# A change to a kernel

A Trainium2 kernel in Tile for eight cores. Each change is traced through the code before it is run; then its result is given, and at the end why.

## The reference

~~~python
import numpy as np
import jax
import jax.numpy as jnp
def _softmax(x, axis=-1):
    return jax.nn.softmax(x, axis=axis)
def _gelu(x):
    return jax.nn.gelu(x, approximate=True)
def _silu(x):
    return jax.nn.silu(x)
def _sigmoid(x):
    return jax.nn.sigmoid(x)
def _layernorm(x, axis=-1, eps=1e-05):
    m = jnp.mean(x, axis=axis, keepdims=True)
    v = jnp.var(x, axis=axis, keepdims=True)
    return (x - m) / jnp.sqrt(v + eps)
def _scatter_add(tgt, idx, src, axis=0):
    return tgt.at[idx].add(src)
def _segment_sum(src, seg, n):
    return jax.ops.segment_sum(src, seg, n)
kernel_name = 'mk_adj_ffn_d1_adj_r2_e1c5f3'
def setup_float32(seed: int=0):
    np.random.seed(seed)
    _w = jnp.asarray
    def _rec_inputs():
        import jax
        import jax.numpy as jnp
        _gk = jax.random.key(0)
        x = -0.0002928 + 1 * jax.random.normal(jax.random.fold_in(_gk, 1), (4096, 256), jnp.float32)
        _w = (1.0 + jnp.arange(4096, dtype=jnp.float32)) ** (-0.5)
        _w = _w / _w.mean()
        _pij = jnp.clip(0.000976562 * _w[:, None] * _w[None, :], 0.0, 1.0)
        _a = jax.random.uniform(jax.random.fold_in(_gk, 2), (4096, 4096)) < _pij
        _a = jnp.logical_or(_a, jnp.eye(4096, dtype=bool))
        _af = _a.astype(jnp.float32)
        _af = _af * jax.random.uniform(jax.random.fold_in(_gk, 3), (4096, 4096), jnp.float32, 0.05, 1)
        adj = _af
        return (x, adj)
    x, adj = _rec_inputs()
    def _L0_gnn_setup():
        import jax, jax.numpy as jnp
        import numpy as np
        N = 4096
        IN_C = 256
        OUT_C = 256
        key = jax.random.key(0)
        k1, k2, k3 = jax.random.split(key, 3)
        x = jax.random.normal(k1, (N, IN_C), dtype=jnp.float32)
        adj = jax.random.uniform(k2, (N, N), dtype=jnp.float32)
        w = jax.random.uniform(k3, (IN_C, OUT_C), dtype=jnp.float32)
        return {'x': x, 'adj': adj, 'w': w}
    _L0_gnn_all = _L0_gnn_setup()
    _L0_gnn_in = {k: v for k, v in _L0_gnn_all.items() if k in ('w',)}
    del _L0_gnn_all
    def _L0_ffn_setup():
        import jax, jax.numpy as jnp
        import numpy as np
        B, S, H, E, K = (8, 2048, 256, 8, 2)
        key = jax.random.key(0)
        ks = jax.random.split(key, 7)
        s_h = 1.0 / np.sqrt(H)
        s_2h = 1.0 / np.sqrt(2 * H)
        return {'x': jax.random.normal(ks[0], (B, S, H), dtype=jnp.float32), 'gate_w': jax.random.uniform(ks[1], (H, E), minval=-s_h, maxval=s_h, dtype=jnp.float32), 'gate_b': jax.random.uniform(ks[2], (E,), minval=-s_h, maxval=s_h, dtype=jnp.float32), 'w1': jax.random.uniform(ks[3], (E, H, 2 * H), minval=-s_h, maxval=s_h, dtype=jnp.float32), 'b1': jax.random.uniform(ks[4], (E, 2 * H), minval=-s_h, maxval=s_h, dtype=jnp.float32), 'w2': jax.random.uniform(ks[5], (E, 2 * H, H), minval=-s_2h, maxval=s_2h, dtype=jnp.float32), 'b2': jax.random.uniform(ks[6], (E, H), minval=-s_2h, maxval=s_2h, dtype=jnp.float32)}
    _L0_ffn_all = _L0_ffn_setup()
    _L0_ffn_in = {k: v for k, v in _L0_ffn_all.items() if k in ('gate_w', 'gate_b', 'w1', 'b1', 'w2', 'b2')}
    del _L0_ffn_all
    return {'x': x, 'adj': adj, 'L0_gnn_w': _L0_gnn_in['w'], 'L0_ffn_gate_w': _L0_ffn_in['gate_w'], 'L0_ffn_gate_b': _L0_ffn_in['gate_b'], 'L0_ffn_w1': _L0_ffn_in['w1'], 'L0_ffn_b1': _L0_ffn_in['b1'], 'L0_ffn_w2': _L0_ffn_in['w2'], 'L0_ffn_b2': _L0_ffn_in['b2']}
def reference_float32(x, adj, L0_gnn_w, L0_ffn_gate_w, L0_ffn_gate_b, L0_ffn_w1, L0_ffn_b1, L0_ffn_w2, L0_ffn_b2):
    import jax
    import jax.numpy as jnp
    def _L0_gnn_ref(x, adj, w):
        import jax, jax.numpy as jnp
        import numpy as np
        N = 4096
        IN_C = 256
        OUT_C = 256
        A = adj + jnp.eye(adj.shape[0], dtype=adj.dtype)
        deg = jnp.sum(A, axis=1)
        d_inv_sqrt = jax.lax.rsqrt(deg)
        A_hat = A * d_inv_sqrt[:, None] * d_inv_sqrt[None, :]
        mm_1 = A_hat @ x
        return jax.nn.elu(mm_1 @ w)
    def _L0_ffn_ref(x, gate_w, gate_b, w1, b1, w2, b2):
        import jax, jax.numpy as jnp
        import numpy as np
        B, S, H, E, K = (8, 2048, 256, 8, 2)
        logits = jnp.einsum('bsh,he->bse', x, gate_w) + gate_b
        topk_vals, topk_idx = jax.lax.top_k(logits, K)
        topk_weights = jax.nn.softmax(topk_vals, axis=-1)
        mask = jax.nn.one_hot(topk_idx, E, dtype=topk_weights.dtype)
        weights = jnp.einsum('bske,bsk->bse', mask, topk_weights)
        h = jax.nn.relu(jnp.einsum('bsh,ehf->bsef', x, w1) + b1)
        expert_out = jnp.einsum('bsef,efh->bseh', h, w2) + b2
        return jnp.einsum('bseh,bse->bsh', expert_out, weights)
    x = x + _L0_gnn_ref(_layernorm(x, axis=-1), adj, L0_gnn_w)
    x = x + _L0_ffn_ref(_layernorm(x, axis=-1)[None], L0_ffn_gate_w, L0_ffn_gate_b, L0_ffn_w1, L0_ffn_b1, L0_ffn_w2, L0_ffn_b2)[0]
    return x
_drawn_inputs = setup_float32
def setup_float32(seed=0):
    import zlib
    import numpy as np
    out = dict(_drawn_inputs(seed))
    spreads = {}
    factors = {'L0_ffn_gate_b': 3.717, 'L0_ffn_b1': 8.0, 'L0_ffn_b2': 7.128}
    for name, (base, spread) in spreads.items():
        noise = np.random.default_rng([zlib.crc32(name.encode()), seed]).standard_normal(out[name].shape)
        drawn = base * np.exp(spread * noise) if base else spread * noise
        out[name] = jnp.asarray(drawn.astype(out[name].dtype))
    for name, factor in factors.items():
        out[name] = (out[name] * factor).astype(out[name].dtype)
    return out
def setup_inputs():
    return {k: jnp.asarray(v).astype(jnp.bfloat16) for k, v in setup_float32(0).items()}
def reference(**inputs):
    out = reference_float32(**{k: v.astype(jnp.float32) for k, v in inputs.items()})
    return jax.tree.map(lambda v: v.astype(jnp.bfloat16), out)
~~~

## The kernel

This version passes the check below.

~~~python
from concourse import bass, mybir
from concourse.libnrt import (
    PhysicalAddress,
    get_dma_mask_from_physical,
    logical_to_physical_core_id,
)
from concourse.masks import make_identity
F32 = mybir.dt.float32
BF = mybir.dt.bfloat16
U32 = mybir.dt.uint32
ACT = mybir.ActivationFunctionType
ALU = mybir.AluOpType
AX = mybir.AxisListType
NCORES = 8
P = 128
N = 4096
ROWS = N // NCORES
NT = ROWS // P
C = 256
E = 8
F = 512
NF = F // P
EPS = 1e-5
def input_shard_spec():
    return {"adj": (("core_a", "core_b", "hbm"), None)}
def kernel(tc, ins, outs):
    nc = tc.nc
    x, adj, out = ins["x"], ins["adj"], outs[0]
    groups = [list(range(NCORES))]
    ET = mybir.EngineType
    with (
        tc.sbuf_pool(name="sb", bufs=1) as sb,
        tc.sbuf_pool(name="wk", bufs=2) as wk,
        tc.psum_pool(name="psa", bufs=4) as pa_,
        tc.psum_pool(name="psb", bufs=4) as pb_,
    ):
        nc.scalar.preload_act_table_set("natural_log_exp_and_others")
        HW = ROWS // 2
        TH = NT // 2
        pid_g = nc.gpsimd.partition_id()
        xo = sb.tile([P, NT, C], BF, name="xo")
        nc.gpsimd.dma_start(out=xo[:], in_=x[bass.ds(pid_g * ROWS, ROWS), :].rearrange("(t p) c -> p t c", p=P))
        identb = sb.tile([P, P], BF, name="identb")
        make_identity(nc, identb[:])
        identf = sb.tile([P, P], F32, name="identf")
        epsc = sb.tile([P, 1], F32, name="epsc")
        nc.vector.memset(epsc[:], EPS)
        CH = 1024
        NCH = N // CH
        nb = CH // P
        a = sb.tile([P, NT, N], BF, name="a")
        xa = sb.tile([P, NCORES, NT, C], BF, name="xa")
        xr = x.rearrange("(r t p) c -> p r t c", t=NT, p=P)
        wg = sb.tile([P, 2, C], BF, name="wg")
        gw = sb.tile([P, 2, E], BF, name="gw")
        gb = sb.tile([1, E], BF, name="gb")
        b1r = sb.tile([E * NF, P], BF, name="b1r")
        b2 = sb.tile([E, C], BF, name="b2")
        w1 = sb.tile([P, E, 2, F], BF, name="w1")
        w2 = sb.tile([P, E, NF, C], BF, name="w2")
        def behind(load, ins_):
            if ins_ is not None:
                tc.add_manual_dep(
                    load.ins, ins_.ins.name,
                    mybir.DependencyInfo(mybir.DependencyClass.Sync, mybir.DependencyReason.DATA),
                    reason="keep the DMA queues short for the exchange",
                )
        def load_a(q, after=None):
            t, c = divmod(q, NCH)
            behind(nc.sync.dma_start(out=a[:, t, c * CH:(c + 1) * CH], in_=adj[t * P:(t + 1) * P, c * CH:(c + 1) * CH]), after)
        def load_x(g, t, after=None):
            behind(nc.sync.dma_start(out=xa[:, 4 * g:4 * g + 4, t, :], in_=xr[:, 4 * g:4 * g + 4, t, :]), after)
        def load_small():
            nc.sync.dma_start(out=wg[:], in_=ins["L0_gnn_w"].rearrange("(k p) c -> p k c", p=P))
            nc.sync.dma_start(out=gw[:], in_=ins["L0_ffn_gate_w"].rearrange("(k p) e -> p k e", p=P))
            nc.sync.dma_start(out=gb[:], in_=ins["L0_ffn_gate_b"].rearrange("(o e) -> o e", o=1))
            nc.sync.dma_start(out=b1r[:], in_=ins["L0_ffn_b1"].rearrange("e (f p) -> (e f) p", p=P))
            nc.sync.dma_start(out=b2[:], in_=ins["L0_ffn_b2"][:, :])
        def load_w(after):
            for g in range(4):
                behind(nc.sync.dma_start(
                    out=w1[:, 2 * g:2 * g + 2, :, :],
                    in_=ins["L0_ffn_w1"][2 * g:2 * g + 2].rearrange("e (k p) f -> p e k f", p=P),
                ), after)
                nc.sync.dma_start(
                    out=w2[:, 2 * g:2 * g + 2, :, :],
                    in_=ins["L0_ffn_w2"][2 * g:2 * g + 2].rearrange("e (k p) c -> p e k c", p=P),
                )
        mv = sb.tile([P, NT, 2], F32, name="mv")
        ve = sb.tile([P, NT], F32, name="ve")
        def stats(hf):
            for t in range(hf * TH, (hf + 1) * TH):
                st = wk.tile([P, 6], F32, name="st")
                nc.vector.bn_stats(out=st[:], in_=xo[:, t, :])
                nc.vector.bn_aggr(out=mv[:, t, :], in_=st[:])
            sl = slice(hf * TH, (hf + 1) * TH)
            nc.vector.tensor_scalar(out=ve[:, sl], in0=mv[:, sl, 1], scalar1=EPS, scalar2=None, op0=ALU.add)
        at = sb.tile([P, N // P, ROWS], BF, name="at")
        degp = sb.tile([P, NT, NCH], F32, name="degp")
        deg = sb.tile([P, NT], F32, name="deg")
        dinv = sb.tile([P, NT], F32, name="dinv")
        sbo = sb.tile([P, 2, 2, TH], F32, name="sbo")
        yo = sb.tile([P, NT, C], BF, name="yo")
        y = sb.tile([P, N // P, C], BF, name="y")
        rvs = [sb.tile([2 * TH, NCORES, P], F32, name=f"rv{hf}") for hf in range(2)]
        sg = sb.tile([P, 2, NCORES, 2 * TH], F32, name="sg")
        pts = {}
        def rowsum(q):
            t, c = divmod(q, NCH)
            junk = wk.tile([P, CH], BF, name="junk")
            nc.vector.tensor_scalar(
                out=junk[:], in0=a[:, t, c * CH:(c + 1) * CH], scalar1=1.0, scalar2=0.0,
                op0=ALU.mult, op1=ALU.add, accum_out=degp[:, t, c:c + 1],
            )
        def flip(q):
            t, c = divmod(q, NCH)
            pts[q] = pa_.tile([P, nb, P], BF, name="pt", tag="A")
            for k in range(nb):
                nc.tensor.transpose(pts[q][:, k, :], a[:, t, c * CH + k * P:c * CH + (k + 1) * P], identb[:])
        def flipped(q):
            t, c = divmod(q, NCH)
            dst = at[:, c * nb:(c + 1) * nb, t * P:(t + 1) * P]
            if c == 1:
                nc.vector.tensor_copy(dst, pts.pop(q)[:])
            else:
                nc.scalar.activation(dst, pts.pop(q)[:], ACT.Copy)
        sbts = {}
        def scales_a(hf):
            sl = slice(hf * TH, (hf + 1) * TH)
            nc.vector.tensor_reduce(out=deg[:, sl], in_=degp[:, sl, :], axis=AX.X, op=ALU.add)
            q = wk.tile([P, TH], F32, name="q")
            nc.vector.scalar_tensor_tensor(out=q[:], in0=deg[:, sl], scalar=1.0, in1=ve[:, sl], op0=ALU.add, op1=ALU.mult)
            lq = wk.tile([P, TH], F32, name="lq")
            nc.scalar.activation(lq[:], q[:], ACT.Ln)
            nc.scalar.activation(sbo[:, hf, 0, :], lq[:], ACT.Exp, scale=-0.5)
            nc.vector.scalar_tensor_tensor(
                out=sbo[:, hf, 1, :], in0=mv[:, sl, 0], scalar=-1.0, in1=sbo[:, hf, 0, :], op0=ALU.mult, op1=ALU.mult
            )
        def scales_b(cc, hf):
            sbp = pa_.tile([2 * TH, P], F32, name="sbp", tag="A")
            nc.tensor.transpose(sbp[:], sbo[:, hf, :, :].rearrange("p a t -> p (a t)"), identf[:])
            sbt = wk.tile([2 * TH, P], F32, name="sbt")
            done = nc.vector.tensor_copy(sbt[:], sbp[:])
            inc = cc.remote_dma_broadcast_einops(rvs[hf][:], sbt[:], remote_sem=cc.sems[hf], repeat="R p f -> S p R f")
            return inc, done
        def own(hf):
            sl = slice(hf * TH, (hf + 1) * TH)
            for tt in range(TH):
                t = hf * TH + tt
                nc.gpsimd.tensor_scalar(
                    out=yo[:, t, :], in0=xo[:, t, :], scalar1=sbo[:, hf, 0, tt:tt + 1], scalar2=sbo[:, hf, 1, tt:tt + 1],
                    op0=ALU.mult, op1=ALU.add,
                )
            ld = wk.tile([P, TH], F32, name="ld")
            nc.scalar.activation(ld[:], deg[:, sl], ACT.Ln, bias=1.0)
            nc.scalar.activation(dinv[:, sl], ld[:], ACT.Exp, scale=-0.5)
        def spread(hf):
            sgp = pa_.tile([P, NCORES, 2 * TH], F32, name="sgp", tag="A")
            for r in range(NCORES):
                nc.tensor.transpose(sgp[:, r, :], rvs[hf][:, r, :], identf[0:2 * TH, 0:2 * TH])
            nc.vector.tensor_copy(sg[:, hf, :, :], sgp[:])
        def scaled(hf, tt, r, eng=None):
            (eng or nc.vector).tensor_scalar(
                out=y[:, r * NT + hf * TH + tt, :], in0=xa[:, r, hf * TH + tt, :],
                scalar1=sg[:, hf, r, tt:tt + 1], scalar2=sg[:, hf, r, TH + tt:TH + tt + 1],
                op0=ALU.mult, op1=ALU.add,
            )
        ac = [[pb_.tile([P, HW], F32, name=f"ac{half}{k}", tag="B") for k in range(2)] for half in range(2)]
        aggT = sb.tile([P, 2, ROWS], BF, name="aggT")
        JS = [(r, tt) for g in range(2) for tt in range(TH) for r in range(4 * g, 4 * g + 4)]
        def gnn(hf, half, w0, w1_, js):
            for r, tt in js:
                J = r * NT + hf * TH + tt
                for k in range(2):
                    nc.tensor.matmul(
                        ac[half][k][:, w0:w1_], lhsT=y[:, J, k * P:(k + 1) * P],
                        rhs=at[:, J, half * HW + w0:half * HW + w1_],
                        start=(hf == 0 and (r, tt) == JS[0]),
                        stop=(hf == 1 and (r, tt) == JS[-1]),
                    )
        def gnn_own(half):
            for k in range(2):
                for t in range(half * TH, (half + 1) * TH):
                    nc.tensor.matmul(
                        ac[half][k][:, (t - half * TH) * P:(t - half * TH + 1) * P], lhsT=yo[:, t, k * P:(k + 1) * P], rhs=identb[:],
                        start=False, stop=False,
                    )
        def gnn_out(half):
            i0 = half * HW
            nc.vector.tensor_copy(aggT[:, 0, i0:i0 + HW], ac[half][0][:])
            nc.scalar.activation(aggT[:, 1, i0:i0 + HW], ac[half][1][:], ACT.Copy)
        xm1 = sb.tile([P, NT, C], F32, name="xm1")
        h = sb.tile([P, NT, C], F32, name="h")
        acc = sb.tile([P, NT, C], F32, name="acc")
        ob = sb.tile([P, NT, C], BF, name="ob")
        xnT = sb.tile([P, 2, ROWS], BF, name="xnT")
        wt = sb.tile([P, NT, E], F32, name="wt")
        iota8 = sb.tile([P, E], F32, name="iota8")
        ones1 = sb.tile([1, P], BF, name="ones1")
        b1T = sb.tile([P, E * NF], F32, name="b1T")
        gbuf = sb.tile([P, NCORES - 1, NT, C], BF, name="gbuf")
        zs, tmp = {}, {}
        def ep_z(t, pool, tag):
            zs[t] = pool.tile([P, C], F32, name="z", tag=tag)
            for k in range(2):
                nc.tensor.matmul(
                    zs[t][:], lhsT=aggT[:, k, t * P:(t + 1) * P], rhs=wg[:, k, :], start=(k == 0), stop=(k == 1)
                )
            ex = wk.tile([P, C], F32, name="ex")
            nc.scalar.activation(ex[:], zs[t][:], ACT.Exp, scale=dinv[:, t:t + 1])
            m = wk.tile([P, C], F32, name="m")
            nc.vector.scalar_tensor_tensor(
                out=m[:], in0=ex[:], scalar=1.0, in1=xm1[:, t, :], op0=ALU.min, op1=ALU.add
            )
            tmp[t] = m
        def ep_h(t):
            rl = wk.tile([P, C], F32, name="rl")
            nc.scalar.activation(rl[:], zs.pop(t)[:], ACT.Relu, scale=dinv[:, t:t + 1])
            nc.vector.tensor_add(h[:, t, :], tmp.pop(t)[:], rl[:])
            st = wk.tile([P, 6], F32, name="st2")
            nc.vector.bn_stats(out=st[:], in_=h[:, t, :])
            mv2 = wk.tile([P, 2], F32, name="mv2")
            nc.vector.bn_aggr(out=mv2[:], in_=st[:])
            tmp[t] = mv2
        def ep_n(t):
            mv2 = tmp.pop(t)
            rs = wk.tile([P, 1], F32, name="rs")
            nc.scalar.activation(rs[:], mv2[:, 1:2], ACT.Ln, bias=epsc[:])
            rs2 = wk.tile([P, 1], F32, name="rs2")
            nc.scalar.activation(rs2[:], rs[:], ACT.Exp, scale=-0.5)
            xn = wk.tile([P, C], BF, name="xn")
            nc.vector.tensor_scalar(
                out=xn[:], in0=h[:, t, :], scalar1=mv2[:, 0:1], scalar2=rs2[:], op0=ALU.subtract, op1=ALU.mult
            )
            tmp[t] = xn
        def ep_t(t, pool, tag):
            xn = tmp.pop(t)
            px = pool.tile([P, 2, P], BF, name="px", tag=tag)
            for k in range(2):
                nc.tensor.transpose(px[:, k, :], xn[:, k * P:(k + 1) * P], identb[:])
            nc.vector.tensor_copy(xnT[:, :, t * P:(t + 1) * P], px[:])
        def gate_top(ts, pool, tag):
            n = len(ts)
            lg = pool.tile([P, n, E], F32, name="lg", tag=tag)
            for i, t in enumerate(ts):
                for k in range(2):
                    nc.tensor.matmul(
                        lg[:, i, :], lhsT=xnT[:, k, t * P:(t + 1) * P], rhs=gw[:, k, :], start=(k == 0), stop=False
                    )
                nc.tensor.matmul(lg[:, i, :], lhsT=ones1[:], rhs=gb[:], start=False, stop=True)
            ls = wk.tile([P, n, E], F32, name="ls")
            nc.vector.tensor_copy(ls[:], lg[:])
            mx = wk.tile([P, n, E], F32, name="mx")
            ix = wk.tile([P, n, E], U32, name="ix")
            for i in range(n):
                nc.vector.max_with_indices(mx[:, i, :], ix[:, i, :], ls[:, i, :])
            gg = wk.tile([P, 2, n], F32, name="gg")
            dm = wk.tile([P, n], F32, name="dm")
            nc.vector.tensor_sub(dm[:], mx[:, :, 1], mx[:, :, 0])
            e2 = wk.tile([P, n], F32, name="e2")
            nc.scalar.activation(e2[:], dm[:], ACT.Exp)
            ixf = wk.tile([P, 2, n], F32, name="ixf")
            nc.vector.tensor_copy(ixf[:], ix[:, :, 0:2].rearrange("p n j -> p j n"))
            tmp["gate"] = (gg, e2, ixf)
        def gate_w(ts):
            n = len(ts)
            gg, e2, ixf = tmp.pop("gate")
            oh = wk.tile([P, 2, n, E], F32, name="oh")
            nc.vector.tensor_tensor(
                out=oh[:].rearrange("p j n e -> p (j n) e"),
                in0=iota8[:].unsqueeze(1).to_broadcast([P, 2 * n, E]),
                in1=ixf[:].rearrange("p j n -> p (j n)").unsqueeze(2).to_broadcast([P, 2 * n, E]),
                op=ALU.is_equal,
            )
            p1 = wk.tile([P, n], F32, name="p1")
            nc.vector.tensor_scalar(out=p1[:], in0=e2[:], scalar1=1.0, scalar2=None, op0=ALU.add)
            nc.vector.reciprocal(gg[:, 0, :], p1[:])
            nc.vector.tensor_mul(gg[:, 1, :], gg[:, 0, :], e2[:])
            nc.vector.tensor_tensor(
                out=oh[:].rearrange("p j n e -> p (j n) e"), in0=oh[:].rearrange("p j n e -> p (j n) e"),
                in1=gg[:].rearrange("p j n -> p (j n)").unsqueeze(2).to_broadcast([P, 2 * n, E]),
                op=ALU.mult,
            )
            nc.vector.tensor_add(wt[:, ts[0]:ts[0] + n, :], oh[:, 0, :, :], oh[:, 1, :, :])
        def gate_b(ts, pool, tag):
            n = len(ts)
            wp = pool.tile([E, n, P], F32, name="wp", tag=tag)
            for i, t in enumerate(ts):
                nc.tensor.transpose(wp[:, i, :], wt[:, t, :], identf[:])
            wT = wk.tile([E, n, P], BF, name="wT")
            nc.vector.tensor_copy(wT[:], wp[:])
            tmp["wT"] = wT
        def gate_h(ts, base, pool, tag):
            n = len(ts)
            wT = tmp.pop("wT")
            bp = pool.tile([P, n, C], F32, name="bp", tag=tag)
            for i in range(n):
                nc.tensor.matmul(bp[:, i, :], lhsT=wT[:, i, :], rhs=b2[:], start=True, stop=True)
            nc.vector.tensor_add(base[:, ts[0]:ts[0] + n, :], base[:, ts[0]:ts[0] + n, :], bp[:])
        hTs = {}
        def moe_up(ts, e):
            i0, w = ts[0] * P, len(ts) * P
            hT = wk.tile([P, NF, w], BF, name="hT", tag=f"hT{w}")
            hTs[ts[0], e] = hT
            for f in range(NF):
                hp = pa_.tile([P, w], F32, name="hp", tag="A")
                for k in range(2):
                    nc.tensor.matmul(
                        hp[:], lhsT=w1[:, e, k, f * P:(f + 1) * P], rhs=xnT[:, k, i0:i0 + w],
                        start=(k == 0), stop=(k == 1),
                    )
                bias = b1T[:, e * NF + f:e * NF + f + 1]
                if len(ts) == 1 and f == 3:
                    nc.vector.tensor_scalar(out=hT[:, f, :], in0=hp[:], scalar1=bias, scalar2=0.0, op0=ALU.add, op1=ALU.max)
                else:
                    nc.scalar.activation(hT[:, f, :], hp[:], ACT.Relu, bias=bias)
        def moe_down(ts, e):
            hT = hTs.pop((ts[0], e))
            for n, t in enumerate(ts):
                yp = pb_.tile([P, C], F32, name="yp", tag="B")
                for f in range(NF):
                    nc.tensor.matmul(
                        yp[:], lhsT=hT[:, f, n * P:(n + 1) * P], rhs=w2[:, e, f, :],
                        start=(f == 0), stop=(f == NF - 1),
                    )
                src = h if e == 0 else acc
                dst = ob if e == E - 1 else acc
                nc.vector.scalar_tensor_tensor(
                    out=dst[:, t, :], in0=yp[:], scalar=wt[:, t, e:e + 1], in1=src[:, t, :],
                    op0=ALU.mult, op1=ALU.add,
                )
        ORD = {ET.PE, ET.Activation, ET.DVE, ET.Pool, ET.SP}
        with (
            tc.collective(replica_groups=groups, shared_outs=[v[:] for v in rvs], sems=2) as cc,
            tc.manual_schedule(engines=ORD),
        ):
            for q in range(10):
                load_a(q)
            load_x(0, 0)
            load_x(0, 1)
            nc.vector.tensor_copy(identf[:], identb[:])
            for q in range(7):
                rowsum(q)
                flip(q)
                if q > 0:
                    flipped(q - 1)
            stats(0)
            rowsum(7)
            flip(7)
            flipped(6)
            scales_a(0)
            flip(8)
            inc0, gate0 = scales_b(cc, 0)
            load_x(1, 0, after=gate0)
            load_x(1, 1)
            for q in range(10, 16):
                load_a(q)
            for g in range(2):
                for t in range(TH, NT):
                    load_x(g, t)
            load_small()
            flipped(7)
            own(0)
            rowsum(8)
            flip(9)
            flipped(8)
            flipped(9)
            cc.wait_inc(cc.sems[0], inc0, acquire=[rvs[0][:]])
            spread(0)
            def first(n0, n1):
                for n in range(n0, n1):
                    r, tt = JS[n]
                    scaled(0, tt, r, nc.gpsimd if n % 4 == 3 else None)
                    gnn(0, 0, 0, HW, JS[n:n + 1])
            def cross(c):
                gnn(0, 1, 0, HW, [(r, tt) for r in (2 * c, 2 * c + 1) for tt in range(TH)])
            first(0, 8)
            rowsum(9)
            stats(1)
            first(8, 16)
            rowsum(10)
            flip(10)
            gnn_own(0)
            flipped(10)
            for q in (11, 12, 13, 14):
                rowsum(q)
                flip(q)
                flipped(q)
                if q >= 13:
                    cross(q - 13)
            rowsum(15)
            flip(15)
            scales_a(1)
            cross(2)
            inc1, gate1 = scales_b(cc, 1)
            load_w(gate1)
            flipped(15)
            own(1)
            nc.gpsimd.tensor_scalar(out=xm1[:], in0=xo[:], scalar1=-1.0, scalar2=None, op0=ALU.add)
            cc.wait_inc(cc.sems[1], inc1, acquire=[rvs[1][:]])
            gnn_own(1)
            cross(3)
            spread(1)
            for n, (r, tt) in enumerate(JS):
                scaled(1, tt, r)
            for e in range(E):
                nc.gpsimd.memset(iota8[:, e:e + 1], float(e))
            nc.gpsimd.memset(ones1[:], 1.0)
            nc.gpsimd.memset(gbuf[:], 0.0)
            pid_s = nc.sync.partition_id()
            gnn(1, 0, 0, HW, JS)
            gnn_out(0)
            gnn(1, 1, 0, HW, JS[0:3])
            ep_z(0, pa_, "A")
            ep_h(0)
            ep_z(1, pa_, "A")
            ep_n(0)
            ep_h(1)
            gnn(1, 1, 0, HW, JS[3:12])
            b1p = pa_.tile([P, E * NF], BF, name="b1p", tag="A")
            nc.tensor.transpose(b1p[:], b1r[:], identb[0:E * NF, 0:E * NF])
            ep_t(0, pa_, "A")
            ep_n(1)
            nc.vector.tensor_copy(b1T[:], b1p[:])
            gnn(1, 1, 0, HW, JS[12:16])
            ep_t(1, pa_, "A")
            gnn_out(1)
        outr = out.rearrange("(r t p) c -> p r t c", t=NT, p=P)
        parts = [[0, 1], [2], [3]]
        units = [(ts, e) for ts in parts for e in range(E)]
        B = (pb_, "B")
        side = [
            lambda: ep_z(2, *B),
            lambda: ep_h(2),
            lambda: ep_n(2),
            lambda: (ep_z(3, *B), ep_t(2, *B)),
            lambda: ep_h(3),
            lambda: ep_n(3),
            lambda: ep_t(3, *B),
            lambda: gate_b([0, 1], *B),
            lambda: gate_h([0, 1], acc, *B),
            lambda: gate_top([2, 3], *B),
            lambda: gate_w([2, 3]),
            lambda: gate_b([2, 3], *B),
            lambda: gate_h([2, 3], h, *B),
        ]
        def aside():
            job = side.pop(0) if side else None
            if job:
                job()
        MO = {ET.PE, ET.Activation, ET.DVE}
        with tc.collective(replica_groups=groups, shared_outs=[gbuf[:]], sems=len(parts)) as cc:
            with tc.manual_schedule(engines=MO):
                gate_top([0, 1], *B)
                moe_up(*units[0])
                gate_w([0, 1])
            for n, ts in enumerate(parts):
                with tc.manual_schedule(engines=MO):
                    for e in range(E):
                        u = n * E + e
                        if u + 1 < len(units):
                            moe_up(*units[u + 1])
                        aside()
                        moe_down(*units[u])
                        aside()
                t0, t1 = ts[0], ts[-1] + 1
                for arm in tc.SwitchCoreId([ET.Pool], n=128):
                    rank = arm.logical % NCORES
                    base = arm.logical - rank
                    dst_phys = logical_to_physical_core_id(base, arm.node_id_4)
                    if rank == 0:
                        total = 0
                        for r in range(1, NCORES):
                            src = logical_to_physical_core_id(base + r, arm.node_id_4)
                            total += bin(get_dma_mask_from_physical(src, dst_phys)).count("1")
                        cc.wait_entry_barrier(synchronizes=[gbuf[:]])
                        cc.wait_inc(cc.sems[n], total, acquire=[gbuf[:, :, t0:t1, :]])
                    else:
                        pa = PhysicalAddress.from_phys(dst_phys, node_id=arm.node_id_4)
                        cc.remote_dma(
                            gbuf[:, rank - 1, t0:t1, :],
                            ob[:, t0:t1, :],
                            remote_sem=cc.sems[n],
                            pid=pa.pnc,
                            routing_id=pa.rid,
                            dma_engine_mask=get_dma_mask_from_physical(arm.pa.phys, dst_phys),
                        )
                nc.sync.dma_start(
                    out=out[bass.ds(pid_s * ROWS + t0 * P, (t1 - t0) * P), :].rearrange("(t p) c -> p t c", p=P),
                    in_=ob[:, t0:t1, :],
                )
                with tc.If(pid_s == 0):
                    for t in ts:
                        nc.sync.dma_start(out=outr[:, 1:, t, :], in_=gbuf[:, :, t, :])
~~~

## The check

Each version is built for the chip and then run in the instruction-level simulator with its race detector on. The run must end, and the outputs must be finite and agree with the reference within bounds. A version can fail by a data race, a semaphore race, a deadlock, NaN or inf, wrong values, a read of memory that it has not written, or a refusal by the build. The simulator fills memory that was never written with NaN and refuses most reads of bytes that still belong to an earlier tile. Tile gives a tile its slot at its first write; tiles of one tag take their slots in the order in which the code first writes them, while other ready work may be reordered; a deadlock over slots is found when the kernel is built. The race detector takes semaphore waits and drains, with what follows from them, as order. Queue order serves between TensorE's matmuls and transposes, except in the row-tile case below; on another engine it does not order a compute instruction's write after an earlier compute instruction's read, whatever the distance. It also counts as data races, when nothing orders them, two engines on one PSUM bank and 32-partition quadrant, reads included; two matmuls from different row tiles of one tiling mode into one bank and quadrant; and two Pool instructions in which different Q7 cores both read or both write the same 16 partitions, the cores being counted from each operand's start partition. A wait on an engine's compute instruction covers its earlier compute instructions. Most reads of SBUF or PSUM bytes last written under another tensor's name are refused, padding included.

## Change 1, to the kernel above

~~~diff
--- before.py
+++ after.py
@@ -37,9 +37,7 @@
         nc.scalar.preload_act_table_set("natural_log_exp_and_others")
         HW = ROWS // 2
         TH = NT // 2
-        pid_g = nc.gpsimd.partition_id()
         xo = sb.tile([P, NT, C], BF, name="xo")
-        nc.gpsimd.dma_start(out=xo[:], in_=x[bass.ds(pid_g * ROWS, ROWS), :].rearrange("(t p) c -> p t c", p=P))
         identb = sb.tile([P, P], BF, name="identb")
         make_identity(nc, identb[:])
         identf = sb.tile([P, P], F32, name="identf")
@@ -138,11 +136,11 @@
             )
         def scales_b(cc, hf):
             sbp = pa_.tile([2 * TH, P], F32, name="sbp", tag="A")
-            nc.tensor.transpose(sbp[:], sbo[:, hf, :, :].rearrange("p a t -> p (a t)"), identf[:])
+            flip_sb = nc.tensor.transpose(sbp[:], sbo[:, hf, :, :].rearrange("p a t -> p (a t)"), identf[:])
             sbt = wk.tile([2 * TH, P], F32, name="sbt")
-            done = nc.vector.tensor_copy(sbt[:], sbp[:])
+            nc.vector.tensor_copy(sbt[:], sbp[:])
             inc = cc.remote_dma_broadcast_einops(rvs[hf][:], sbt[:], remote_sem=cc.sems[hf], repeat="R p f -> S p R f")
-            return inc, done
+            return inc, flip_sb
         def own(hf):
             sl = slice(hf * TH, (hf + 1) * TH)
             for tt in range(TH):
@@ -159,12 +157,13 @@
             for r in range(NCORES):
                 nc.tensor.transpose(sgp[:, r, :], rvs[hf][:, r, :], identf[0:2 * TH, 0:2 * TH])
             nc.vector.tensor_copy(sg[:, hf, :, :], sgp[:])
-        def scaled(hf, tt, r, eng=None):
-            (eng or nc.vector).tensor_scalar(
-                out=y[:, r * NT + hf * TH + tt, :], in0=xa[:, r, hf * TH + tt, :],
-                scalar1=sg[:, hf, r, tt:tt + 1], scalar2=sg[:, hf, r, TH + tt:TH + tt + 1],
-                op0=ALU.mult, op1=ALU.add,
-            )
+        def scaled(hf, tt, r, eng):
+            o, i = y[:, r * NT + hf * TH + tt, :], xa[:, r, hf * TH + tt, :]
+            sc, bi = sg[:, hf, r, tt:tt + 1], sg[:, hf, r, TH + tt:TH + tt + 1]
+            if eng is nc.scalar:
+                nc.scalar.activation(o, i, ACT.Identity, scale=sc, bias=bi)
+            else:
+                eng.tensor_scalar(out=o, in0=i, scalar1=sc, scalar2=bi, op0=ALU.mult, op1=ALU.add)
         ac = [[pb_.tile([P, HW], F32, name=f"ac{half}{k}", tag="B") for k in range(2)] for half in range(2)]
         aggT = sb.tile([P, 2, ROWS], BF, name="aggT")
         JS = [(r, tt) for g in range(2) for tt in range(TH) for r in range(4 * g, 4 * g + 4)]
@@ -334,21 +333,31 @@
             tc.collective(replica_groups=groups, shared_outs=[v[:] for v in rvs], sems=2) as cc,
             tc.manual_schedule(engines=ORD),
         ):
-            for q in range(10):
+            for q in range(4):
+                load_a(q)
+            pid_s = nc.sync.partition_id()
+            nc.sync.dma_start(out=xo[:], in_=x[bass.ds(pid_s * ROWS, ROWS), :].rearrange("(t p) c -> p t c", p=P))
+            for q in range(4, 10):
                 load_a(q)
             load_x(0, 0)
             load_x(0, 1)
-            nc.vector.tensor_copy(identf[:], identb[:])
-            for q in range(7):
+            for q in range(5):
                 rowsum(q)
                 flip(q)
                 if q > 0:
                     flipped(q - 1)
+                if q == 0:
+                    nc.vector.tensor_copy(identf[:], identb[:])
             stats(0)
+            for q in (5, 6):
+                rowsum(q)
+                flip(q)
+                flipped(q - 1)
             rowsum(7)
             flip(7)
             flipped(6)
             scales_a(0)
+            rowsum(8)
             flip(8)
             inc0, gate0 = scales_b(cc, 0)
             load_x(1, 0, after=gate0)
@@ -361,68 +370,74 @@
             load_small()
             flipped(7)
             own(0)
-            rowsum(8)
+            rowsum(9)
             flip(9)
             flipped(8)
-            flipped(9)
             cc.wait_inc(cc.sems[0], inc0, acquire=[rvs[0][:]])
             spread(0)
             def first(n0, n1):
                 for n in range(n0, n1):
                     r, tt = JS[n]
-                    scaled(0, tt, r, nc.gpsimd if n % 4 == 3 else None)
+                    scaled(0, tt, r, {1: nc.scalar, 3: nc.gpsimd}.get(n % 4, nc.vector))
                     gnn(0, 0, 0, HW, JS[n:n + 1])
             def cross(c):
                 gnn(0, 1, 0, HW, [(r, tt) for r in (2 * c, 2 * c + 1) for tt in range(TH)])
             first(0, 8)
-            rowsum(9)
+            flipped(9)
             stats(1)
-            first(8, 16)
+            first(8, 12)
             rowsum(10)
             flip(10)
+            flipped(10)
+            first(12, 16)
+            rowsum(11)
+            flip(11)
+            flipped(11)
+            rowsum(12)
+            flip(12)
+            flipped(12)
             gnn_own(0)
-            flipped(10)
-            for q in (11, 12, 13, 14):
-                rowsum(q)
-                flip(q)
-                flipped(q)
-                if q >= 13:
-                    cross(q - 13)
+            rowsum(13)
+            flip(13)
+            flipped(13)
+            rowsum(14)
+            flip(14)
+            cross(0)
+            flipped(14)
             rowsum(15)
+            scales_a(1)
             flip(15)
-            scales_a(1)
-            cross(2)
+            flipped(15)
+            cross(1)
             inc1, gate1 = scales_b(cc, 1)
             load_w(gate1)
-            flipped(15)
             own(1)
+            cross(2)
+            cc.wait_inc(cc.sems[1], inc1, acquire=[rvs[1][:]])
+            spread(1)
+            gnn_own(1)
+            for n, (r, tt) in enumerate(JS):
+                scaled(1, tt, r, nc.vector if n % 4 != 1 else nc.scalar)
             nc.gpsimd.tensor_scalar(out=xm1[:], in0=xo[:], scalar1=-1.0, scalar2=None, op0=ALU.add)
-            cc.wait_inc(cc.sems[1], inc1, acquire=[rvs[1][:]])
-            gnn_own(1)
-            cross(3)
-            spread(1)
-            for n, (r, tt) in enumerate(JS):
-                scaled(1, tt, r)
             for e in range(E):
                 nc.gpsimd.memset(iota8[:, e:e + 1], float(e))
             nc.gpsimd.memset(ones1[:], 1.0)
             nc.gpsimd.memset(gbuf[:], 0.0)
-            pid_s = nc.sync.partition_id()
             gnn(1, 0, 0, HW, JS)
             gnn_out(0)
-            gnn(1, 1, 0, HW, JS[0:3])
+            cross(3)
             ep_z(0, pa_, "A")
+            ep_z(1, pa_, "A")
             ep_h(0)
-            ep_z(1, pa_, "A")
+            ep_h(1)
             ep_n(0)
-            ep_h(1)
-            gnn(1, 1, 0, HW, JS[3:12])
+            ep_n(1)
+            gnn(1, 1, 0, HW, JS[0:10])
             b1p = pa_.tile([P, E * NF], BF, name="b1p", tag="A")
             nc.tensor.transpose(b1p[:], b1r[:], identb[0:E * NF, 0:E * NF])
             ep_t(0, pa_, "A")
-            ep_n(1)
             nc.vector.tensor_copy(b1T[:], b1p[:])
-            gnn(1, 1, 0, HW, JS[12:16])
+            gnn(1, 1, 0, HW, JS[10:16])
             ep_t(1, pa_, "A")
             gnn_out(1)
         outr = out.rearrange("(r t p) c -> p r t c", t=NT, p=P)
@@ -430,18 +445,23 @@
         units = [(ts, e) for ts in parts for e in range(E)]
         B = (pb_, "B")
         side = [
+            None,
             lambda: ep_z(2, *B),
             lambda: ep_h(2),
-            lambda: ep_n(2),
-            lambda: (ep_z(3, *B), ep_t(2, *B)),
+            None,
+            lambda: (ep_n(2), ep_z(3, *B)),
             lambda: ep_h(3),
-            lambda: ep_n(3),
+            None,
+            lambda: (ep_t(2, *B), ep_n(3)),
+            None,
+            lambda: gate_b([0, 1], *B),
             lambda: ep_t(3, *B),
-            lambda: gate_b([0, 1], *B),
             lambda: gate_h([0, 1], acc, *B),
             lambda: gate_top([2, 3], *B),
             lambda: gate_w([2, 3]),
+            None,
             lambda: gate_b([2, 3], *B),
+            None,
             lambda: gate_h([2, 3], h, *B),
         ]
         def aside():
@@ -451,8 +471,8 @@
         MO = {ET.PE, ET.Activation, ET.DVE}
         with tc.collective(replica_groups=groups, shared_outs=[gbuf[:]], sems=len(parts)) as cc:
             with tc.manual_schedule(engines=MO):
+                moe_up(*units[0])
                 gate_top([0, 1], *B)
-                moe_up(*units[0])
                 gate_w([0, 1])
             for n, ts in enumerate(parts):
                 with tc.manual_schedule(engines=MO):
~~~

### Trace

1. Hunks in order.
 - Top: `pid_g` and the Pool load of `xo` go; `xo` is loaded later on SP.
 - `scales_b`: returns the TensorE transpose `flip_sb` in place of the DVE copy; tag A tile `sbp`.
 - `scaled`: gains an ACT branch, `ACT.Identity` with `[P,1]` scale and bias; touches `y`, `xa`, `sg`.
 - Main schedule: `pid_s` and the `xo` load after four `load_a`; `identf` copy, `stats`, `rowsum`, `flip`, `flipped`, `cross`, `gnn_own`, `xm1` are reordered; tag A slots and the `ac` banks.
 - Epilogue: `cross(3)` moved, `ep_*` regrouped, the last gnn split 0:10 and 10:16.
 - `side`: jobs regrouped and `None` entries added.
 - First `moe_up` before `gate_top`: tags A, B, hT256.

2. `xo` on SP. `pid_g` has no other printed use. `pid_s = nc.sync.partition_id()` precedes `dma_start(out=xo[:], ...)` on the same engine, and the later uses (`out[bass.ds(pid_s * ROWS...` and `tc.If(pid_s == 0)`) stay on it. Readers of `xo` are `stats`, `own` and `xm1`, all written after the load, so Tile sees each as a read after a write. `identf` is copied at q == 0; its first reader is the transpose in `scales_b(cc, 0)`, later.

3. The gate. Can SP wait on something that waits on SP? `load_x(1, 0, after=gate0)` waits for the transpose of `sbo`, which needs `degp` for q 0..7 and `ve`. SP has by then issued a chunks 0..9 and `xo`. TensorE also does flip(0)..flip(8) first, all within 0..9. For gate1 the needs are chunks 8..15, x groups and rvs[0]; SP issues all of chunks 10..15, the x loads and `load_small` before `load_w`. No cycle. The printed code does not show what `nc.tensor.transpose` returns; its use as `.ins` is taken as for the copy.

4. ACT `scaled`. `sc` and `bi` are fp32 `[P,1]` SBUF columns, in and out bf16 SBUF. The Trainium skill's ScalarE page says an ACTIVATE computes func(scale·in+bias) with per-partition pointer operands, and that identity-type fillers sit in every set, so the value is the same affine. `first` sends n%4 == 1 to ACT and 3 to Pool; each n writes its own `y` block, and the gnn matmul on that block follows. Pool operands start at partition 0 over 128 partitions, so each core keeps its own 16.

5. Tag A slots (4). At flip(8) pt7 and pt8 are open, then `sbp`. `flipped(7)` is written before flip(9), so pt9 makes at most pt8, sbp, pt9 open, and sbp has its copy written already. `flipped(8)` comes next, then sgp with pt9 still open: two. `first(0, 8)` takes no A tile. flipped(9) has c = 1, a DVE copy. Chunks 10..13 are flipped at once; pt14 closes before pt15. Then: sbp, sgp, z0, z1, where `ep_z(0)` and `ep_z(1)` are both open with sgp already copied. No allocation needs a release written later.

6. Does `cross` read `at` before it is filled? `cross(c)` reads columns 256..511 at J of ranks 2c and 2c+1, that is 8c..8c+7, written by flipped(8+c) and flipped(12+c). cross(0) follows flipped(8) and flipped(12); cross(1) follows 9 and 13; cross(2) follows 10 and 14; cross(3) follows 11 and 15. All sources are written first.

7. Accumulation. Half 0: start at `JS[0]`, n = 0 of `first(0, 8)`; `gnn_own(0)` comes later, stop in `gnn(1, 0, ...)`. Half 1: the first matmul is cross(0) at (0,0), the start; then cross(1), cross(2), `gnn_own(1)`, cross(3), JS[0:10], JS[10:16], with stop on JS[15]. Counts: 16 hf-0 blocks, 16 hf-1 blocks, two own blocks. `gnn_own(1)` needs yo of t 2,3 from `own(1)`, which precedes it. `rowsum` runs for 8..15 all before `scales_a(1)`, as does `stats(1)`. The sums are complete.

8. Epilogue buffers with bufs=2. `m` for t 0 and 1 are both live, then both `mv2`, then both `xn`: two of each, never three. `xm1` is written on Pool before `ep_z(0)` reads it. `ep_z(0)` reads aggT columns of half 0, written by `gnn_out(0)`. These close.

9. `side`, run by hand. The list now has 18 entries: 0 None, 1 z2, 2 h2, 3 None, 4 (n2, z3), 5 h3, 6 None, 7 (t2, n3), 8 None, 9 gate_b01, 10 t3, 11 gate_h01, 12 gate_top23, 13 gate_w23, 14 None, 15 gate_b23, 16 None, 17 gate_h23. `job = side.pop(0) if side else None` consumes a None as one call, and each unit u makes two calls: 2u before `moe_down`, 2u+1 after it.
 - u = 0: entries 0, 1. u = 3: 6, 7, so xnT for t = 2 is ready before `moe_up(*units[8])`, emitted in u = 7. u = 5: entries 10, 11; acc of t 0,1 exists since u = 0 and `ob` is made at u = 7, so `gate_h([0, 1], acc)` is in time.
 - u = 6: 12, 13, so `wt` for t = 2 exists before u = 8.
 - u = 7: 14, 15.
 - u = 8: moe_up(9), entry 16 (None), moe_down(8), entry 17.

10. Is entry 17 in time? Unit 8 is `([2], 0)`. In `moe_down`, `src = h if e == 0 else acc`, so it computes acc[:,2] = yp·wt + h[:,2]. Only afterwards does `gate_h([2, 3], h, *B)` do `nc.vector.tensor_add(base[...], base[...], bp[:])` on h[:,2:4]. Nothing reads h[:,2] again: e = 1..7 read acc. Before the change the same job was entry 12, first call of u = 6, ahead of unit 8. Now the weighted b2 term is missing from tile t = 2 on every core. Tile t = 3 first reads h at u = 16, so it keeps the term. Tile orders the late write after the read, as written, so this is a stable wrong result with no race.

11. Size of the loss. b2 is uniform within ±1/√512 × 7.128, about ±0.315, a spread near 0.18; the two gate weights sum to 1, so the missing term has a spread of about 0.13 to 0.18 and reaches 0.3. It hits 128 of each core's 512 rows. bf16 rounding on values of order one is below 0.01, so the gap is far above rounding. The bounds themselves are not printed.

12. Remaining places. hT has two live tiles at most (u and u+1). Tag B: z3 opens at entry 4 and closes at entry 5, across the two yp of unit 2, under four. `moe_up(*units[0])` before `gate_top` uses tag A and xnT of t 0,1, and `wt` is still written before `moe_down(0)`. The final stores and semaphore totals are unchanged.

13. Weighing. The slot, gate, accumulation and new ACT checks all close. The fault that remains is certain on every schedule: the padded `side` list pushes `gate_h([2, 3], h)` behind the unit that consumes h for t = 2. The run should end with finite output lacking the b2 bias in a quarter of the rows. The forecast is wrong values.

Verdict before the run: it gives wrong values (chance of passing: 6 in 100).

### Result

The version gave wrong values.

~~~text
AssertionError: relative error 2.879722e-02 > 2e-2
assert 0.028797215189738316 < 0.02
~~~

## Trying a fix

Step 10 found it: the assertion's relative error of 0.0288 against 0.02 fits a b2 term lost on one row tile in four, t = 2, in `h`. The repair must run `gate_h([2, 3], h, *B)` before `moe_down` of unit 8; dropping the `None` directly before it suffices.

~~~diff
--- before.py
+++ after.py
@@ -462,5 +462,4 @@
             None,
             lambda: gate_b([2, 3], *B),
-            None,
             lambda: gate_h([2, 3], h, *B),
         ]
~~~

The list now has 17 entries, and the last, number 16, is the first call of u = 8, after `moe_up(*units[9])` and before `moe_down(*units[8])`. So h[:, 2] holds the b2 term when it is read, and t = 3 reads it much later. `gate_b([2, 3])` is entry 15, so `wT` exists; `bp` takes one tag B slot after `wp` is copied. A smaller numeric fault could hide beneath the lost bias, but the other jobs keep their places. Chance of passing: 93 in 100.

The patched version passed the check.

The pass confirms that `gate_h([2, 3], h, *B)` as the first call of u = 8, ahead of `moe_down(*units[8])`, cures the fault; the patched version was not run on a chip. It gives up one padding `None`, so `gate_b` and `gate_h` lose the idle call between them. Deleting the `None` before `lambda: gate_b([2, 3], *B)` instead would also place `gate_h` at index 16; that was not run.

## Why change 1 failed

An in-place update must be written before the read that should see it, because Tile keeps the written order of dependent accesses. Here `src = h if e == 0 else acc` gives `h` one read per row tile in `moe_down`. Before the change the same job stood at index 12, the first call of u = 6, two units ahead of that read. The same program would lose the term on a chip too (not run).

The trace in hindsight. The forecast was right. Steps 9 and 10 decided it, with the count of 18 entries and two calls a unit.

One slip, without effect: step 6 says that `cross(c)` reads "8c..8c+7". With hf = 0 and tt in 0, 1 the blocks are 8c, 8c+1, 8c+4 and 8c+5, four of the eight; the required `flipped` calls are named rightly.

Step 3 rested on an unseen return value of `nc.tensor.transpose`. The patched version keeps that gate and passes, so that doubt is settled for the check. Step 11 could not know the bound; it is 2e-2, exceeded by a factor of about 1.44.

To carry over. When a change pads or regroups a list of jobs popped at fixed points of a loop, recompute each job's index and confirm that every in-place update still comes after the write it adds to and before the last read that can carry it to the output. For `h` that is the one read at e = 0; for `acc` it is the read at e = 7, so `gate_h([0, 1], acc, *B)` may come several units later.
